# A change to a kernel

A Trainium2 kernel in Tile for eight cores. Each change is traced through the code before it is run; then its result is given, and at the end why.

## The inputs

From the reference program:

~~~python
kernel_name = 'mk_flamingo_gated_d1_seqx_r4_59e8da'
~~~

The reference program's inputs, by name, type and shape, before any split over the cores:

~~~text
x: bfloat16 [4, 512, 512]
fside_BxS2xS2_0: bfloat16 [4, 512, 512]
ctx_1024: bfloat16 [4, 512, 256]
g_xattn: bfloat16 [1]
g_ffn: bfloat16 [1]
L0_ffn_gate_w: bfloat16 [16, 512]
L0_ffn_w_gate: bfloat16 [16, 512, 352]
L0_ffn_w_up: bfloat16 [16, 512, 352]
L0_ffn_w_down: bfloat16 [16, 352, 512]
L0_ffn_ws_gate: bfloat16 [512, 704]
L0_ffn_ws_up: bfloat16 [512, 704]
L0_ffn_ws_down: bfloat16 [704, 512]
~~~

## The kernel

This version passes the check below. Parts that the changes do not touch are left out, as marked.

~~~python
import concourse.bass as bass
from concourse import mybir
from concourse.libnrt import ArmIdentity, get_dma_mask_from_physical
F32 = mybir.dt.float32
BF = mybir.dt.bfloat16
F16 = mybir.dt.float16
I32 = mybir.dt.int32
U32 = mybir.dt.uint32
U16 = mybir.dt.uint16
ALU = mybir.AluOpType
AF = mybir.ActivationFunctionType
AX = mybir.AxisListType
E = mybir.EngineType
GROUPS = [list(range(8))]
CORES = ("core_a", "core_b", "hbm")
PAIRS = ("core_a", "core_b")
EPS = 1e-6
LN_EPS = 1e-5
MAGIC = 1536.0
BIG = 2048.0
ROWS = 2304
MCH = [(0, 128), (128, 128), (256, 96)]
SCH = [(0, 128), (128, 128), (256, 128), (384, 128), (512, 128), (640, 64)]
def input_shard_spec():
    return {
        "x": (PAIRS, "hbm", None),
        "fside_BxS2xS2_0": (PAIRS, None, None),
        "ctx_1024": (PAIRS, None, None),
        "L0_ffn_w_gate": (CORES, None, None),
        "L0_ffn_w_up": (CORES, None, None),
        "L0_ffn_w_down": (CORES, None, None),
    }
def kernel(tc, ins, outs):
    nc = tc.nc
    V, S, G, T = nc.vector, nc.scalar, nc.gpsimd, nc.tensor
# ... lines 36 to 38 left out
    def after(ins_, *events):
        for e in events:
            tc.add_manual_dep(
                ins_.ins, e.ins.name,
                mybir.DependencyInfo(mybir.DependencyClass.Sync, mybir.DependencyReason.DATA),
                reason="load order",
            )
        return ins_
    with (
# ... lines 48 to 51 left out
        tc.psum_pool(name="ps", bufs=7) as pp,
        tc.psum_pool(name="fin", bufs=1) as fp,
        tc.manual_schedule(engines={E.PE, E.Activation, E.DVE, E.Pool, E.SP}),
    ):
        def st(shape, dt=F32, name=None, pool=None, **k):
            return (pool or sp).tile(shape, dt, name=name, **k)
        def ps(shape, dt=F32):
            return pp.tile(shape, dt, name="ps", tag="ps")
        def fl(t):
            return t[:].rearrange("p a b -> p (a b)")
# ... lines 62 to 79 left out
        xg = nc.dram_tensor("xg", [2560, 514], U16)
        wt = nc.dram_tensor("wt", [2560, 16], F16)
        yp = nc.dram_tensor("yp", [ROWS, 512], BF)
        e255d = nc.dram_tensor("e255d", [16, 512], BF)
# ... lines 84 to 86 left out
        m_all = st([128, 8, 32], F16, "m_all")
        parts = [st([128, 8, 256], BF, f"parts{q}") for q in range(4)]
        fin_all = [st([128, 8, 256], BF, f"fin_all{q}") for q in range(4)]
        zero = st([128, 1056], BF, "zero", cp)
        V.memset(zero[:, 0:512], 0.0)
# ... lines 92 to 94 left out
        def table(f):
            S.activation(warm[:], lneps[:], f)
# ... lines 97 to 106 left out
        V.tensor_scalar(out=id32[:], in0=iota_f[:], scalar1=col[:], scalar2=None, op0=ALU.is_equal)
        idb = st([128, 128], BF, "idb", cp)
        V.tensor_copy(idb[:], id32[:])
        id16 = st([128, 128], F16, "id16", cp)
        S.copy(id16[:], id32[:])
        hot = fp.tile([128, 512], F32, name="hot")
        def heat(n, cols=512):
            for _ in range(n):
                T.matmul(hot[:, 0:cols], zero[:, 0:128], zero[:, 0:cols], start=True, stop=True)
        heat(6)
        cc_ctx = tc.collective(
            replica_groups=GROUPS, sems=22,
            shared_outs=[amx_all[:], ama_all[:], wq[:], xg[:, :], wt[:, :], m_all[:], e255d[:, :]]
            + [t[:] for t in parts] + [t[:] for t in fin_all],
        )
        with cc_ctx as cc:
            sems = cc.sems
            def send(i, dst, src, **kind):
                return cc.remote_dma_broadcast_einops(dst, src, remote_sem=sems[i], **kind)
            def bcast(i, dst, src, **kind):
                inc = send(i, dst, src, **kind)
                return cc.wait_inc(sems[i], inc, acquire=[dst])
            def stats(src, j, mv):
                b6 = rp.tile([128, 6], F32, name="b6")
                V.bn_stats(out=b6[:], in_=src)
                V.bn_aggr(out=mv[:, j], in_=b6[:])
            def rowbc(colt, n, b=None, lo=0):
                b = b or ps([128, n, 128])
                for c in range(n):
                    T.transpose(b[:, lo + c], colt[:, lo + c:lo + c + 1].broadcast_to([128, 128]), id32[:])
                return b
# ... lines 138 to 159 left out
            def iota_part(i):
                G.tensor_scalar(out=iotaL[:, 32 * i:32 * i + 32], in0=iota_i[:, 32 * i:32 * i + 32].unsqueeze(2).broadcast_to([128, 32, 16]), scalar1=-BIG, scalar2=None, op0=ALU.add)
            iota_part(0)
            mv = st([128, 2, 2], F32, "mv")
# ... lines 164 to 184 left out
            V.tensor_tensor(out=ta[:, 0], in0=aw[:, 0], in1=aw[:, 1], op=ALU.max)
            V.tensor_reduce(out=amx[:, 0], in_=pT[0][:], axis=AX.X, op=ALU.max, apply_absolute_value=True)
            V.tensor_reduce(out=amx[:, 1], in_=pT[1][:], axis=AX.X, op=ALU.max, apply_absolute_value=True)
            got1 = bcast(0, amx_all[:], fl(amx), repeat="R p f -> S p R f")
            G.memset(zero[:, 512:1056], 0.0)
# ... lines 190 to 196 left out
            def colmax_t(t, n):
                p = ps([128, n, 128], BF)
                for c in range(n):
                    T.transpose(p[:, c], t[:, c * 128:(c + 1) * 128], idb[:])
                return p
            def colmax(p, n, name):
                m = st([128, n], F32, name + "m")
                V.tensor_reduce(out=m[:], in_=p[:], axis=AX.X, op=ALU.max, apply_absolute_value=True)
                m1 = st([128, n], F32, name + "m1")
                V.tensor_scalar(out=m1[:], in0=m[:], scalar1=EPS, scalar2=None, op0=ALU.max)
                r = st([128, n], F32, name + "r")
                V.reciprocal(r[:], m1[:])
                return r
# ... lines 210 to 221 left out
            for o in range(2):
                for c in range(4):
                    T.transpose(dp[:, o, c * 128:(c + 1) * 128], dw_sb[:, c, o * 128:(o + 1) * 128], idb[:])
            S.copy(dwT[:], dp[:])
            x1 = st([128, 2, 512], F32, "x1")
            adw, qb = [x1[:, o].bitcast(BF).rearrange("p (a b) -> p a b", a=4) for o in range(2)]
            heat(6)
            cdm = st([128, 2], F32, "cdm")
            def cd_max(o):
                V.tensor_reduce(out=cdm[:, o:o + 1], in_=dwT[:, o], axis=AX.X, op=ALU.max, apply_absolute_value=True)
            wsg = st([128, 4, 704], BF, "wsg", wp)
            sg_in = ins["L0_ffn_ws_gate"].rearrange("(c p) i -> p c i", p=128)
# ... lines 234 to 238 left out
            def load_expert(k, got=None):
                a = st([128, 4, 352], BF, f"wg{k}", wp)
                ld = nc.sync.dma_start(out=a[:], in_=ins["L0_ffn_w_gate"][k].rearrange("(c p) i -> p c i", p=128))
                if got is not None:
                    after(ld, got)
                b = st([128, 4, 352], BF, f"wu{k}", wp)
                nc.sync.dma_start(out=b[:], in_=ins["L0_ffn_w_up"][k].rearrange("(c p) i -> p c i", p=128))
                c = st([128, 3, 512], BF, f"wd{k}", wp)
                nc.sync.dma_start(out=c[:, 0:2], in_=ins["L0_ffn_w_down"][k, 0:256].rearrange("(c p) h -> p c h", p=128))
                nc.sync.dma_start(out=c[0:96, 2], in_=ins["L0_ffn_w_down"][k, 256:352])
                wg.append(a); wu.append(b); wd.append(c)
            load_expert(0)
            def smooth(mx, n, wr, name):
                pm = mx
                q = st([128, n], F32, name + "q")
                V.scalar_tensor_tensor(out=q[:], in0=pm[:], scalar=EPS, in1=wr[:], op0=ALU.max, op1=ALU.mult)
                s = st([128, n], F32, name + "s")
                S.activation(s[:], q[:], AF.Sqrt)
                s2 = st([128, n], F32, name + "s2")
                V.tensor_scalar(out=s2[:], in0=s[:], scalar1=EPS, scalar2=None, op0=ALU.max)
                r = st([128, n], F32, name + "r")
                V.reciprocal(r[:], s2[:])
                return s2, r
# ... lines 262 to 270 left out
            def scales(rm, sc, inv):
                V.tensor_scalar(out=sc, in0=rm, scalar1=EPS, scalar2=1.0 / 127.0, op0=ALU.max, op1=ALU.mult)
                V.reciprocal(inv, sc)
            def rowmax(mag, row, acc, n):
                junk = rp.tile([128, n], BF, name=f"junk{n}")
                V.tensor_tensor_reduce(out=junk[:], in0=mag, in1=row, scale=1.0, scalar=0.0, op0=ALU.mult, op1=ALU.max, accum_out=acc)
            def quant(src, inv, nk, eng=None):
                q = rp.tile([128, nk * 128], F16, name=f"q{nk}{eng is V}")
                if eng is V:
                    V.tensor_scalar(out=q[:], in0=src, scalar1=inv, scalar2=MAGIC, op0=ALU.mult, op1=ALU.add)
                else:
                    S.activation(q[:], src, AF.Copy, scale=inv, bias=MAGIC)
                p = ps([128, nk, 128], F16)
                for k in range(nk):
                    T.transpose(p[:, k], q[:, k * 128:(k + 1) * 128], id16[:])
                return p
            def evac(eng, dst, p):
                if eng is S:
                    S.activation(dst, p[:], AF.Copy, bias=-MAGIC)
                else:
                    V.tensor_scalar(out=dst, in0=p[:], scalar1=-MAGIC, scalar2=None, op0=ALU.add)
            ws = st([128, 2, 512], F32, "ws")
            xs = st([128, 2, 512], F32, "xs")
# ... lines 294 to 305 left out
            def mine(t, i):
                return t[:, bass.ds(par + 2 * i, 1)].rearrange("p o d -> p (o d)")
            def w_max(i):
                rowmax(mine(aw, i), fl(sb), w1_(wm, i), 512)
            def x_max(j):
                rowmax(ax[:, j], fl(rb), w1_(xm, j), 512)
            def sc_(rm, sc):
                V.tensor_scalar(out=sc, in0=rm, scalar1=EPS, scalar2=1.0 / 127.0, op0=ALU.max, op1=ALU.mult)
# ... lines 314 to 335 left out
            for arm in tc.SwitchCoreId([E.Pool], n=128):
# ... lines 337 to 339 left out
                back = get_dma_mask_from_physical(to.phys, arm.pa.phys)
                cc.remote_dma(wq[:, 1], wq[:, 0], remote_sem=sems[4], pid=to.pnc, routing_id=to.rid, dma_engine_mask=mask)
                gotp = cc.wait_inc(sems[4], bin(back).count("1"), acquire=[wq[:, 1]])
            xscb_p = rowbc(xsc, 2)
            xscb = st([128, 256], F32, "xscb")
# ... lines 345 to 349 left out
            table(AF.Silu)
            tg = st([128, 2], F32, "tg", cp)
            S.activation(tg[:], gx_sb[:], AF.Tanh)
            evac(V, xq(1), px1)
            evac(V, xq(0), px0)
# ... lines 355 to 372 left out
            def hid(o, i):
                V.scalar_tensor_tensor(out=hs[:, o, i], in0=hp[o, i][:], scalar=w1_(scales_of(o), i), in1=xscb[:], op0=ALU.mult, op1=ALU.mult)
                if i == 0:
                    S.activation(sg[:, o], hs[:, o, 0], AF.Silu)
            def unit(o):
                V.tensor_tensor(out=aT[:, o], in0=sg[:, o], in1=hs[:, o, 1], op=ALU.mult)
            def unit_max(o):
                V.tensor_reduce(out=ama[:, o:o + 1], in_=aT[:, o], axis=AX.X, op=ALU.max, apply_absolute_value=True)
            hid(0, 0)
            hid(1, 0)
# ... lines 383 to 395 left out
            for j in range(2):
                for c in range(4):
                    T.transpose(pxT[:, j, c], x_sb[:, j, c * 128:(c + 1) * 128], idb[:])
            table(AF.Sqrt)
            S.copy(gwT[:], pg[:])
            S.copy(xT, pxT[:])
            tmp3 = st([128, 4, 16], F32, "tmp3")
            def split3(eng, src, pieces, n, last=None):
                t = tmp3[:, 0:n]
                eng.tensor_copy(pieces[:, :, 0], src[:])
                eng.tensor_tensor(out=t, in0=src[:], in1=pieces[:, :, 0], op=ALU.subtract)
                eng.tensor_copy(pieces[:, :, 1], t)
                (last or eng).tensor_tensor(out=pieces[:, :, 2], in0=t, in1=pieces[:, :, 1], op=ALU.subtract)
            def sum3(out_, p):
                V.tensor_reduce(out=out_[:], in_=p[:].rearrange("p a s e -> p a e s"), axis=AX.X, op=ALU.add)
            gw3 = st([128, 4, 3, 16], BF, "gw3")
            split3(G, gwT, gw3, 4)
# ... lines 413 to 417 left out
            load_expert(1, gotp)
            wsd = st([128, 6, 512], BF, "wsd", wp)
            after(nc.sync.dma_start(out=wsd[:, 0:5], in_=ins["L0_ffn_ws_down"][0:640].rearrange("(c p) h -> p c h", p=128)), got2)
            nc.sync.dma_start(out=wsd[0:64, 5], in_=ins["L0_ffn_ws_down"][640:704])
            nc.sync.dma_start(out=xg[1024:1280].rearrange("(p j) d -> p (j d)", j=2), in_=zero[:, 0:1028].bitcast(U16))
            nc.sync.dma_start(out=wt[1024:1280].rearrange("(p j) d -> p (j d)", j=2), in_=zero[:, 0:32].bitcast(F16))
            yz = yp[:, :].rearrange("(q p j) d -> p q (j d)", p=128, j=2)
            def zero_rows(q0, q1):
                return nc.sync.dma_start(out=yz[:, q0:q1], in_=zero[:, 0:1024].unsqueeze(1).broadcast_to([128, q1 - q0, 1024]))
# ... lines 427 to 448 left out
            def ints(c):
                V.tensor_scalar(out=qb[:, c], in0=qd[:, c], scalar1=-MAGIC, scalar2=None, op0=ALU.add)
            def row_max(p, m):
                V.tensor_reduce(out=m, in_=p[:], axis=AX.X, op=ALU.max, apply_absolute_value=True)
            sp_ = rowbc(s3, 2)
            sp2 = rowbc(s3, 2)
            def ds_max(c):
                rowmax(adw[:, c], fl(sp_), dm[:, c:c + 1], 256)
            def sc_inv(c0, c1):
                sc_(dm[:, c0:c1], dsc[:, c0:c1])
                return lambda: V.reciprocal(dinv[:, c0:c1], dsc[:, c0:c1])
# ... lines 460 to 481 left out
            inv()
            V.tensor_scalar(out=dst[:], in0=dsc[:], scalar1=tg[:, 0:1], scalar2=None, op0=ALU.mult)
            row_max(pa_[1], am[:, 1:2])
            V.tensor_tensor(out=gs_[:], in0=gwT[:], in1=dst[:].unsqueeze(2).broadcast_to([128, 4, 16]), op=ALU.mult)
            dscb_p = rowbc(dst, 4)
            dscb = st([128, 512], F32, "dscb")
            qs = [qd[:, c] for c in range(4)] + [rp.tile([128, 256], F16, name="qa") for c in range(2)]
            tq = [ps([128, 2, 256], F16) for c in range(3)]
            def quant_q(n, eng):
                src, inv_ = (wsn[:, n], dinv[:, n:n + 1]) if n < 4 else (pa_[n - 4][:], ainv[:, n - 4:n - 3])
                if eng is V:
                    V.tensor_scalar(out=qs[n], in0=src, scalar1=inv_, scalar2=MAGIC, op0=ALU.mult, op1=ALU.add)
                else:
                    S.activation(qs[n], src, AF.Copy, scale=inv_, bias=MAGIC)
            def turn_q(n):
                for k in range(2):
                    T.transpose(tq[n // 2][:, k, (n % 2) * 128:(n % 2) * 128 + 128], qs[n][:, k * 128:(k + 1) * 128], id16[:])
# ... lines 499 to 532 left out
            ex = st([128, 2, 18], F32, "ex")
            rs2 = st([128, 2, 1], F32, "rs2")
            nb = st([128, 2], F32, "nb")
            hrs = st([128, 2], F32, "hrs")
            xb = st([128, 2, 512], BF, "xb")
            xcb = st([128, 2, 512], BF, "xcb")
            sq = st([128, 2, 512], BF, "sq")
            sum1 = st([128, 2], F32, "sum1")
# ... lines 541 to 555 left out
            def centered(j, lo=0, hi=512):
                V.scalar_tensor_tensor(out=xcb[:, j, lo:hi], in0=t1[:, j, lo:hi], scalar=mean[:, j:j + 1], in1=x_sb[:, j, lo:hi], op0=ALU.subtract, op1=ALU.add)
            def mean_x1(j):
                V.tensor_scalar(out=mean[:, j:j + 1], in0=sum1[:, j:j + 1], scalar1=1.0 / 512.0, scalar2=mv[:, j, 0:1], op0=ALU.mult, op1=ALU.add)
            def gather_x(j, lo=0, hi=512):
                return send(3, xg[1280 * j:1280 * j + 1024, lo:hi].rearrange("(r p) d -> r p d", r=8), xcb[:, j, lo:hi].bitcast(U16), repeat="R p f -> S R p f", local_sem=sems[14])
            V.scalar_tensor_tensor(out=t1[:, 0], in0=yp_[0][:], scalar=asc[:, 0:1], in1=dscb[:], op0=ALU.mult, op1=ALU.mult, accum_out=sum1[:, 0:1])
            S.activation(t1[:, 1], yp_[1][:], AF.Copy, scale=asc[:, 1:2])
# ... lines 564 to 573 left out
            for j in range(2):
                V.scalar_tensor_tensor(out=lg[:, j], in0=lg[:, j], scalar=asc[:, j:j + 1], in1=lgx[:, j], op0=ALU.mult, op1=ALU.add)
            centered(0, 256, 512)
            for j in range(2):
# ... lines 578 to 580 left out
            for e in range(2):
                V.tensor_tensor(out=o12[:, e], in0=iota_f[:, 0:16].unsqueeze(1).broadcast_to([128, 2, 16]), in1=i8[:, :, e:e + 1].broadcast_to([128, 2, 16]), op=ALU.is_equal)
            V.tensor_tensor(out=own[:], in0=o12[:, 0], in1=o12[:, 1], op=ALU.add)
            bcast(2, m_all[:], fl(own), repeat="R p f -> S p R f")
            inc += gather_x(0, 256, 512)
            def row_scale(j):
                S.activation(sd2[:, j:j + 1], var[:, j:j + 1], AF.Sqrt, bias=lneps[:], scale=1.0 / 512.0)
                V.reciprocal(rs2[:, j], sd2[:, j:j + 1])
            def normed(j):
                S.activation(xb[:, j], xcb[:, j], AF.Copy, scale=rs2[:, j])
                p = ps([128, 4, 128], BF)
                for c in range(4):
                    T.transpose(p[:, c], xb[:, j, c * 128:(c + 1) * 128], idb[:])
                return p
            V.tensor_copy(lgm[:, :, 16:18], m8[:, :, 0:2])
            S.activation(sq[:, 0], xcb[:, 0], AF.Square, accum_out=var[:, 0:1])
            row_scale(0)
            S.activation(sq[:, 1], t1[:, 1], AF.Copy, accum_out=sum1[:, 1:2])
# ... lines 599 to 607 left out
            pxb0 = normed(0)
            S.activation(sq[:, 1], xcb[:, 1], AF.Square, accum_out=var[:, 1:2])
            cnt = st([32, 1], F16, "cnt")
            ge = st([128, 2, 16], F32, "ge")
            lo = st([128, 2, 16], F16, "lo")
            R = st([128, 2, 16, 2], F16, "R")
            L = st([128, 2, 128, 16], F16, "L")
# ... lines 615 to 619 left out
            pcnt = ps([32, 1])
            T.matmul(pcnt[:], Mkf, ones[:, 0:1], start=True, stop=True)
            pos = ps([128, 2, 16])
            T.matmul(fl(pos), utri[:], Mkf, start=True, stop=False)
            T.matmul(fl(pos), nbig[:], Mkf, start=False, stop=False)
            V.tensor_copy(cnt[:], pcnt[:])
            T.matmul(fl(pos), cnt[:].broadcast_to([32, 128]), ut32[:], start=False, stop=True)
            heat(1)
            V.tensor_scalar(out=ge[:], in0=pos[:], scalar1=128.0 - BIG, scalar2=None, op0=ALU.is_ge)
            V.scalar_tensor_tensor(out=lo[:], in0=ge[:], scalar=-128.0, in1=pos[:], op0=ALU.mult, op1=ALU.add)
            row_scale(1)
            hc = S.copy(hiT[:, :, 0:128], pxb0[:])
            after(zero_rows(5, 7), hc)
            inc += send(3, xg[:, 512:514].rearrange("(j q) d -> j q d", j=2)[:, 0:1024].rearrange("j (r p) d -> r p j d", r=8), rs2[:].bitcast(U16), repeat="R p j f -> S R p j f", local_sem=sems[14])
            G.tensor_tensor(out=R[:, :, :, 1], in0=vc[:].unsqueeze(1).broadcast_to([128, 2, 16]), in1=ge[:], op=ALU.mult)
            G.tensor_tensor(out=R[:, :, :, 0], in0=vc[:].unsqueeze(1).broadcast_to([128, 2, 16]), in1=R[:, :, :, 1], op=ALU.subtract)
            pi_ = ps([128, 2, 32, 2])
            pi = [pi_[:, k] for k in range(2)]
            def slots(k, i):
                V.tensor_tensor(out=L[:, k, :, i:i + 8], in0=iotaL[:, :, i:i + 8], in1=lo[:, k, i:i + 8].unsqueeze(1).broadcast_to([128, 128, 8]), op=ALU.is_equal)
# ... lines 640 to 642 left out
            def locate(k, lo_=0, hi_=16):
                for i in range(lo_, hi_):
                    T.matmul(pi[k], L[:, k, :, i], R[:, k, i].unsqueeze(1).broadcast_to([128, 32, 2]), start=(i == 0), stop=(i == 15))
            def index(k):
                V.tensor_scalar(out=idx[:, k], in0=pi[k][:, 0], scalar1=1024.0, scalar2=None, op0=ALU.add)
            def rows(k):
                V.scalar_tensor_tensor(out=spare[:, k], in0=pi[k][:, 0], scalar=0.0, in1=dump[:], op0=ALU.is_equal, op1=ALU.mult)
                V.scalar_tensor_tensor(out=row[:, k], in0=pi[k][:, 0], scalar=1024.0, in1=spare[:, k], op0=ALU.add, op1=ALU.add)
            def gather(k, *hhs):
                for hh in hhs or (0, 1):
                    last_gather[0] = G.indirect_dma_start(out=xe[:, k, hh], out_offset=None, in_=xg[:, :],
                                         in_offset=bass.IndirectOffsetOnAxis(ap=idx[:, k, hh:hh + 1], axis=0))
            aS = st([128, 6, 256], BF, "aS")
            wvb = st([128, 2, 80], BF, "wvb")
            G.memset(wvb[:], 0.0)
            def up_mm(wt, xT, o, n, p=None):
                p = p if p is not None else ps([128, 256])
                for k in range(4):
                    T.matmul(p[0:n], wt[:, k, o:o + n], xT[:, k], start=(k == 0), stop=(k == 3))
                return p
            def up_act(dst, pgt, put, n):
                gs = rp.tile([128, 256], F32, name="gs")
                S.activation(gs[0:n], pgt[0:n], AF.Silu)
                V.tensor_tensor(out=dst, in0=gs[0:n], in1=put[0:n], op=ALU.mult)
            def up_half(wt, o, n, j, p):
                t = slice(j * 128, j * 128 + 128)
                for k in range(4):
                    T.matmul(p[0:n, t], wt[:, k, o:o + n], hiT[:, k, t], start=(k == 0), stop=(k == 3))
            def up_piece(wt_g, wt_u, xT, dst, o, n):
                up_act(dst, up_mm(wt_g, xT, o, n), up_mm(wt_u, xT, o, n), n)
            def shared(m):
                o, n = SCH[m]
                up_piece(wsg, wsu, hiT, aS[0:n, m], o, n)
            def weigh(k):
                for hh in (1, 0):
                    G.indirect_dma_start(out=xw[:, k, hh], out_offset=None, in_=wt[:, :],
                                         in_offset=bass.IndirectOffsetOnAxis(ap=idx[:, k, hh:hh + 1], axis=0))
            sh = [ps([128, 2, 256]) for m in range(2)]
            up_half(wsg, 0, 128, 0, sh[0][:, 0])
            up_half(wsu, 0, 128, 0, sh[0][:, 1])
            locate(0, 0, 8)
            pxb1 = normed(1)
            locate(0, 8, 16)
            slots(1, 0)
            index(0)
            V.tensor_copy(hiT[:, :, 128:256], pxb1[:])
            table(AF.Silu)
            V.tensor_scalar(out=hrs[:], in0=rs2[:, :, 0], scalar1=0.5, scalar2=None, op0=ALU.mult)
            V.scalar_tensor_tensor(out=nb[:], in0=m8[:, :, 0], scalar=-1.0, in1=hrs[:], op0=ALU.mult, op1=ALU.mult)
            for j in range(2):
                S.activation(th[:, j], lgm[:, j], AF.Tanh, bias=nb[:, j:j + 1], scale=hrs[:, j:j + 1])
            up_half(wsg, 128, 128, 0, sh[1][:, 0])
            up_half(wsu, 128, 128, 0, sh[1][:, 1])
            for m in range(2):
                up_half(wsg, 128 * m, 128, 1, sh[m][:, 0])
                up_half(wsu, 128 * m, 128, 1, sh[m][:, 1])
            slots(1, 8)
            locate(1)
            cc.wait_inc(sems[3], inc, acquire=[xg[:, :]])
            gather(0)
            rz = st([128, 2], F32, "rz")
            w12 = st([128, 2, 2, 16], F32, "w12")
            wown = st([128, 2, 16], F16, "wown")
            ew = st([128, 2, 2], F32, "ew")
            V.tensor_scalar(out=ex[:], in0=th[:], scalar1=-1.0, scalar2=1.0, op0=ALU.mult, op1=ALU.add)
            V.reciprocal(ex[:], ex[:])
            V.scalar_tensor_tensor(out=fl(ex), in0=fl(th), scalar=1.0, in1=fl(ex), op0=ALU.add, op1=ALU.mult)
            V.tensor_reduce(out=z[:], in_=ex[:, :, 0:16], axis=AX.X, op=ALU.add)
            up_act(aS[:, 0], sh[0][:, 0], sh[0][:, 1], 128)
            index(1)
            gather(1, 0)
            after(zero_rows(7, 9), last_gather[0])
            V.reciprocal(rz[:], z[:])
            V.tensor_tensor(out=ew[:], in0=ex[:, :, 16:18], in1=rz[:].unsqueeze(2).broadcast_to([128, 2, 2]), op=ALU.mult)
            for e in range(2):
                G.tensor_tensor(out=w12[:, e], in0=o12[:, e], in1=ew[:, :, e:e + 1].broadcast_to([128, 2, 16]), op=ALU.mult)
            G.tensor_tensor(out=wown[:], in0=w12[:, 0], in1=w12[:, 1], op=ALU.add)
            incw = send(15, wt[:, :].rearrange("(j q) d -> j q d", j=2)[:, 0:1024].rearrange("j (r p) d -> r p j d", r=8), wown[:], repeat="R p j f -> S R p j f")
            gather(1, 1)
            cc.wait_inc(sems[15], incw, acquire=[wt[:, :]])
            for k in range(2):
                weigh(k)
            sh += [ps([128, 2, 256])]
            up_mm(wsg, hiT, 256, 128, sh[2][:, 0])
            up_half(wsu, 256, 128, 1, sh[2][:, 1])
            xeT = st([128, 2, 4, 256], BF, "xeT")
            aE = st([128, 2, 3, 256], BF, "aE")
            eo = st([128, 2, 2, 512], BF, "eo")
            e255 = st([128, 2, 512], BF, "e255")
            wsl = st([128, 2, 2], F32, "wsl")
            def scale(k, hh):
                rows_ = xe[:, k, hh, 0:512].bitcast(BF)
                V.tensor_scalar(out=rows_, in0=rows_, scalar1=xe[:, k, hh, 512:514].bitcast(F32), scalar2=None, op0=ALU.mult)
            def turn(k, hh, eng):
                p = ps([128, 4, 128], BF)
                for c in range(4):
                    T.transpose(p[:, c], xe[:, k, hh, c * 128:(c + 1) * 128].bitcast(BF), idb[:])
                if eng is S:
                    S.copy(xeT[:, k, :, hh * 128:(hh + 1) * 128], p[:])
                else:
                    V.tensor_copy(xeT[:, k, :, hh * 128:(hh + 1) * 128], p[:])
            def slot_w(k):
                V.tensor_copy(wsl[:, k], xw[:, k, :, bass.ds(pid * 2 + k, 1)])
            def gate_up(k, m):
                o, n = MCH[m]
                up_piece(wg[k], wu[k], xeT[:, k], aE[0:n, k, m], o, n)
            def down_e(k, hh):
                p = ps([128, 512])
                for m, (o, n) in enumerate(MCH):
                    T.matmul(p[:], aE[0:n, k, m, hh * 128:(hh + 1) * 128], wd[k][0:n, m], start=(m == 0), stop=(m == 2))
                if hh:
                    S.activation(eo[:, k, 1], p[:], AF.Copy, scale=wsl[:, k, 1:2])
                else:
                    V.tensor_scalar(out=eo[:, k, 0], in0=p[:], scalar1=wsl[:, k, 0:1], scalar2=None, op0=ALU.mult)
                return p
            def scatter(k):
                prev = None
                for hh in (1, 0):
                    sc = G.indirect_dma_start(out=yp[:, :], out_offset=bass.IndirectOffsetOnAxis(ap=row[:, k, hh:hh + 1], axis=0),
                                              in_=eo[:, k, hh], in_offset=None, **({"compute_op": ALU.add} if k == 1 else {}))
                    if prev is not None:
                        tc.declare_no_dep(sc.ins, prev.ins, reason="rows of one expert are distinct")
                    prev = sc
            def half_mm(p, w, o, n, hh, x=0):
                t = slice(hh * 128, hh * 128 + 128)
                for k in range(4):
                    T.matmul(p[0:n, t], w[:, k, o:o + n], xeT[:, x, k, t], start=(k == 0), stop=(k == 3))
            ep = [ps([128, 2, 256]) for m in range(2)]
            early = [(t[:, 0], t[:, 1]) for t in ep]
            r00 = xe[:, 0, 0, 0:512].bitcast(BF)
            p00 = [ps([128, 2, 128], BF) for h in range(2)]
            for h in range(2):
                V.tensor_scalar(out=r00[:, 256 * h:256 * h + 256], in0=r00[:, 256 * h:256 * h + 256], scalar1=xe[:, 0, 0, 512:514].bitcast(F32), scalar2=None, op0=ALU.mult)
                for c in range(2 * h, 2 * h + 2):
                    T.transpose(p00[h][:, c - 2 * h], r00[:, c * 128:(c + 1) * 128], idb[:])
            up_half(wsu, 256, 128, 0, sh[2][:, 1])
            V.tensor_copy(xeT[:, 0, 0:2, 0:128], p00[0][:])
            V.tensor_copy(xeT[:, 0, 2:4, 0:128], p00[1][:])
            scale(0, 1)
            half_mm(early[0][0], wg[0], *MCH[0], 0)
            half_mm(early[0][1], wu[0], *MCH[0], 0)
            turn(0, 1, V)
            up_act(aS[:, 1], sh[1][:, 0], sh[1][:, 1], 128)
            half_mm(early[1][0], wg[0], *MCH[1], 0)
            half_mm(early[1][1], wu[0], *MCH[1], 0)
            for m in range(2):
                for p, w in zip(early[m], (wg[0], wu[0])):
                    half_mm(p, w, *MCH[m], 1)
                if m == 0:
                    scale(1, 0)
                up_act(aE[:, 0, m], *early[m], 128)
            scale(1, 1)
            gate_up(0, 2)
            turn(1, 0, S)
            turn(1, 1, V)
            slot_w(0)
            rows(0)
            pA = down_e(0, 1)
            down_e(0, 0)
            scatter(0)
            up_act(aS[:, 2], sh[2][:, 0], sh[2][:, 1], 128)
            rows(1)
            gate_up(1, 0)
            gate_up(1, 1)
            S.copy(e255[96:128, 0], pA[96:128])
            slot_w(1)
            pB = {(hh, c): ps([128, 256]) for hh in (1, 0) for c in range(2)}
            o2, n2 = MCH[2]
            g2, u2, s2b = ps([128, 256]), ps([128, 256]), st([128, 256], F32, "s2b")
            def part(hh, *ms):
                for m in ms:
                    o, n = MCH[m]
                    for c in range(2):
                        T.matmul(pB[hh, c][:], aE[0:n, 1, m, hh * 128:(hh + 1) * 128], wd[1][0:n, m, c * 256:(c + 1) * 256], start=(m == 0), stop=(m == 2))
            def act2(hh):
                t = slice(hh * 128, hh * 128 + 128)
                S.activation(s2b[0:n2, t], g2[0:n2, t], AF.Silu)
            def mul2(hh):
                t = slice(hh * 128, hh * 128 + 128)
                V.tensor_tensor(out=aE[0:n2, 1, 2, t], in0=s2b[0:n2, t], in1=u2[0:n2, t], op=ALU.mult)
            def scaled(hh):
                S.activation(eo[:, 1, hh, 0:256], pB[hh, 0][:], AF.Copy, scale=wsl[:, 1, hh:hh + 1])
                V.tensor_scalar(out=eo[:, 1, hh, 256:512], in0=pB[hh, 1][:], scalar1=wsl[:, 1, hh:hh + 1], scalar2=None, op0=ALU.mult)
            half_mm(g2, wg[1], o2, n2, 1, 1)
            half_mm(u2, wu[1], o2, n2, 1, 1)
            act2(1)
            mul2(1)
            part(1, 0, 1)
            half_mm(g2, wg[1], o2, n2, 0, 1)
            act2(0)
            part(1, 2)
            scaled(1)
            half_mm(u2, wu[1], o2, n2, 0, 1)
            mul2(0)
            part(0, 0, 1, 2)
            scaled(0)
            for c in range(2):
                S.copy(e255[96:128, 1, c * 256:(c + 1) * 256], pB[1, c][96:128])
            scatter(1)
            Mm = st([128, 8, 32], F16, "Mm")
            V.tensor_tensor(out=Mm[:], in0=m_all[:], in1=prevm[:, bass.ds(pid * 8, 8)].unsqueeze(2).broadcast_to([128, 8, 32]), op=ALU.mult)
            ms = st([128, 16], F32, "ms")
            V.tensor_reduce(out=ms[:], in_=Mm[:].rearrange("p r (j e) -> p e r j", j=2), axis=AX.XY, op=ALU.add)
            msh = st([128, 16], F16, "msh")
            V.tensor_copy(msh[:], ms[:])
            for m in (3, 4, 5):
                shared(m)
            pe = ps([128, 2, 16])
            for j in range(2):
                T.matmul(pe[:, j], ones[:], msh[:], start=True, stop=False)
                if j == 1:
                    T.matmul(pe[:, j], ones[:], own[:, 0], start=False, stop=False)
                T.matmul(pe[:, j], utri[:], own[:, j], start=False, stop=True)
            V.scalar_tensor_tensor(out=wvb[:, :, 64:80], in0=pe[:], scalar=256.0, in1=wown[:], op0=ALU.is_ge, op1=ALU.mult)
            inc5 = send(5, e255d[:, :].rearrange("(r k) d -> r (k d)", k=2).unsqueeze(0), e255[127:128].rearrange("p k d -> p (k d)"), repeat="R p f -> S p R f")
            quarters = [(j, h) for j in range(2) for h in range(2)]
            G.tensor_tensor(out=x1[:, 0], in0=t1[:, 0], in1=x_sb[:, 0], op=ALU.add)
            def exchange(q, lo=0, hi=128, sem=None):
                j, h = quarters[q]
                src = yp[1280 * j:1280 * j + 1024, 256 * h:256 * h + 256].rearrange("(s p) f -> s p f", p=128)[:, lo:hi]
                return send(sem or 6 + q, parts[q][lo:hi], src, rearrange="R S p f -> S p R f", local_sem=sems[14])
            inc6 = [exchange(0), exchange(1), 0, 0, 0]
            inc2 = exchange(2, 0, 64)
            cc.wait_inc(sems[5], inc5, acquire=[e255d[:, :]])
            nc.sync.dma_start(out=wsd[64:80, 5], in_=e255d[:, :])
            fin = [ps([128, 256]) for q in range(4)]
            def down(q):
                j, h = quarters[q]
                cs = slice(256 * h, 256 * h + 256)
                for m in range(5):
                    T.matmul(fin[q][:], aS[:, m, j * 128:(j + 1) * 128], wsd[:, m, cs], start=(m == 0), stop=False)
            def late(q):
                j, h = quarters[q]
                T.matmul(fin[q][:], aS[0:80, 5, j * 128:(j + 1) * 128], wsd[0:80, 5, 256 * h:256 * h + 256], start=False, stop=False)
            down(0)
            pv = ps([80, 2, 128], BF)
            for j in range(2):
                T.transpose(pv[:, j], wvb[:, j], idb[:])
            V.tensor_copy(aS[64:80, 5].rearrange("p (j t) -> p j t", j=2), pv[64:80])
            V.tensor_tensor(out=x1[:, 1], in0=t1[:, 1], in1=x_sb[:, 1], op=ALU.add)
            down(1)
            for q in range(2):
                late(q)
            rows_all = slice(0, 128)
            def presum(q, n, t):
                V.tensor_tensor(out=parts[q][t, 2 * n - 8:n], in0=parts[q][t, 2 * n - 8:n], in1=parts[q][t, n:8], op=ALU.add)
            def combine(q, n, t):
                for r in range(n):
                    T.matmul(fin[q][t], idb[t, t], parts[q][t, r], start=False, stop=(r == n - 1))
            def arrive(q, t):
                second = q == 3 and t.start
                cc.wait_inc(sems[21 if second else 6 + q], inc6[4 if second else q], acquire=[parts[q][t]])
            def finish(q, t):
                j, h = quarters[q]
                V.scalar_tensor_tensor(out=fin_all[q][t, 0], in0=fin[q][t], scalar=tg[t, 1:2], in1=x1[t, j, 256 * h:256 * h + 256], op0=ALU.mult, op1=ALU.add)
            def rest(i):
                if i == 0:
                    inc6[2] = inc2 + exchange(2, 64, 128)
                    inc6[3] = exchange(3, 0, 64)
                else:
                    inc6[4] = exchange(3, 64, 128, 21)
            def pieces(q, k, mask):
                if (q, k) == (1, 1) and bin(mask).count("1") == 8:
                    return [(64, 80), (80, 96), (96, 112), (112, 120), (120, 128)]
                return [(64 * k, 64 * k + 64)]
            def deliver(*qs):
                for arm in tc.SwitchCoreId([E.Pool, E.SP], n=128):
                    me = arm.logical % 8
                    base = arm.logical - me
                    dst0 = ArmIdentity(phys[base], n=128).pa
                    sent = 0
                    if qs[0] == 0 and not me:
                        for i in range(2):
                            rest(i)
                    for q in qs:
                        j, h = quarters[q]
                        for k in range(2):
                            sem = sems[10 + q] if k == 0 else sems[16 + q]
                            half = slice(64 * k, 64 * k + 64)
                            if me:
                                mask = get_dma_mask_from_physical(arm.pa.phys, dst0.phys)
                                for lo, hi in pieces(q, k, mask):
                                    sent += bin(mask).count("1")
                                    cc.remote_dma(fin_all[q][lo:hi, me], fin_all[q][lo:hi, 0], remote_sem=sem, pid=dst0.pnc, routing_id=dst0.rid, dma_engine_mask=mask, local_sem=sems[20])
                            else:
                                masks = [get_dma_mask_from_physical(ArmIdentity(phys[base + i], n=128).pa.phys, arm.pa.phys) for i in range(1, 8)]
                                cc.wait_inc(sem, sum(bin(m).count("1") * len(pieces(q, k, m)) for m in masks), acquire=[fin_all[q][half]])
                                nc.sync.dma_start(out=out[:].rearrange("b (r j p) d -> j p (b r) d", r=2, j=2)[j, half, :, 256 * h:256 * h + 256], in_=fin_all[q][half])
                        if me and q < 2:
                            rest(q)
                    if me:
                        cc.wait_inc(sems[20], sent, acquire_for_writing=[fin_all[q][:] for q in qs], block_collective=qs[-1] == 3)
            def whole(q, n, t=rows_all):
                arrive(q, t)
                presum(q, n, t)
                combine(q, n, t)
                finish(q, t)
            whole(0, 6)
            down(2)
            late(2)
            whole(1, 6)
            deliver(0, 1)
            down(3)
            late(3)
            whole(2, 6)
            top, bottom = slice(0, 64), slice(64, 128)
            arrive(3, top)
            presum(3, 6, top)
            combine(3, 6, top)
            arrive(3, bottom)
            presum(3, 6, bottom)
            finish(3, top)
            combine(3, 6, bottom)
            finish(3, bottom)
            deliver(2, 3)
            cc.wait_inc(sems[14], 10 * G.remote_dma_broadcast_local_sem_inc, acquire_for_writing=[yp[:, :], xcb[:], rs2[:]], block_collective=True)
~~~

## The check

Each version is built for the chip and then run in the instruction-level simulator with its race detector on. The run must end, and the outputs must be finite and agree with the reference within bounds. A version can fail by a data race, a semaphore race, a deadlock, NaN or inf, wrong values, a read of memory that it has not written, or a refusal by the build. The simulator fills memory that was never written with NaN and refuses most reads of bytes that still belong to an earlier tile. Tile gives a tile its slot at its first write; tiles of one tag take their slots in the order in which the code first writes them, while other ready work may be reordered; a deadlock over slots is found when the kernel is built.

## Change 1, to the kernel above

~~~diff
--- before.py
+++ after.py
@@ -866,6 +866,7 @@
             cc.wait_inc(sems[5], inc5, acquire=[e255d[:, :]])
             nc.sync.dma_start(out=wsd[64:80, 5], in_=e255d[:, :])
             fin = [ps([128, 256]) for q in range(4)]
+            low = {t: ps([128, 256]) for t in (0, 64)}
             def down(q):
                 j, h = quarters[q]
                 cs = slice(256 * h, 256 * h + 256)
@@ -873,7 +874,7 @@
                     T.matmul(fin[q][:], aS[:, m, j * 128:(j + 1) * 128], wsd[:, m, cs], start=(m == 0), stop=False)
             def late(q):
                 j, h = quarters[q]
-                T.matmul(fin[q][:], aS[0:80, 5, j * 128:(j + 1) * 128], wsd[0:80, 5, 256 * h:256 * h + 256], start=False, stop=False)
+                T.matmul(fin[q][:], aS[0:80, 5, j * 128:(j + 1) * 128], wsd[0:80, 5, 256 * h:256 * h + 256], start=False, stop=(q == 3))
             down(0)
             pv = ps([80, 2, 128], BF)
             for j in range(2):
@@ -887,19 +888,21 @@
             def presum(q, n, t):
                 V.tensor_tensor(out=parts[q][t, 2 * n - 8:n], in0=parts[q][t, 2 * n - 8:n], in1=parts[q][t, n:8], op=ALU.add)
             def combine(q, n, t):
+                acc = low[t.start] if q == 3 else fin[q]
                 for r in range(n):
-                    T.matmul(fin[q][t], idb[t, t], parts[q][t, r], start=False, stop=(r == n - 1))
+                    T.matmul(acc[t], idb[t, t], parts[q][t, r], start=(q == 3 and r == 0), stop=(r == n - 1))
             def arrive(q, t):
                 second = q == 3 and t.start
                 cc.wait_inc(sems[21 if second else 6 + q], inc6[4 if second else q], acquire=[parts[q][t]])
             def finish(q, t):
                 j, h = quarters[q]
-                V.scalar_tensor_tensor(out=fin_all[q][t, 0], in0=fin[q][t], scalar=tg[t, 1:2], in1=x1[t, j, 256 * h:256 * h + 256], op0=ALU.mult, op1=ALU.add)
+                V.scalar_tensor_tensor(out=fin_all[q][t, 0], in0=(low[t.start] if q == 3 else fin[q])[t], scalar=tg[t, 1:2], in1=x1[t, j, 256 * h:256 * h + 256], op0=ALU.mult, op1=ALU.add)
             def rest(i):
                 if i == 0:
                     inc6[2] = inc2 + exchange(2, 64, 128)
-                    inc6[3] = exchange(3, 0, 64)
+                    inc6[3] = exchange(3, 0, 32)
                 else:
+                    inc6[3] = 2 * exchange(3, 32, 64)
                     inc6[4] = exchange(3, 64, 128, 21)
             def pieces(q, k, mask):
                 if (q, k) == (1, 1) and bin(mask).count("1") == 8:
@@ -944,7 +947,12 @@
             deliver(0, 1)
             down(3)
             late(3)
-            whole(2, 6)
+            arrive(2, rows_all)
+            presum(2, 6, rows_all)
+            combine(2, 6, rows_all)
+            x13 = x1[:, 1, 256:512]
+            V.scalar_tensor_tensor(out=x13, in0=fin[3][:], scalar=tg[:, 1:2], in1=x13, op0=ALU.mult, op1=ALU.add)
+            finish(2, rows_all)
             top, bottom = slice(0, 64), slice(64, 128)
             arrive(3, top)
             presum(3, 6, top)
@@ -955,4 +963,4 @@
             combine(3, 6, bottom)
             finish(3, bottom)
             deliver(2, 3)
-            cc.wait_inc(sems[14], 10 * G.remote_dma_broadcast_local_sem_inc, acquire_for_writing=[yp[:, :], xcb[:], rs2[:]], block_collective=True)
+            cc.wait_inc(sems[14], 11 * G.remote_dma_broadcast_local_sem_inc, acquire_for_writing=[yp[:, :], xcb[:], rs2[:]], block_collective=True)
~~~

### Trace

1. The diff, hunk by hunk.
 - Hunk 1 adds `low = {t: ps([128, 256]) for t in (0, 64)}`: two more tiles of tag "ps", 1 KiB per partition each, padded to one bank.
 - Hunk 2: `late` closes its group for q == 3.
 - Hunk 3: `combine` and `finish` use `low[t.start]` for q == 3, and `combine` opens a group there at r == 0.
 - Hunk 4, `rest`: exchange 3 top goes out as rows 0:32 and 32:64, the second part from `rest(1)`; `inc6[3]` becomes twice one increment. This touches sems[9] and sems[14].
 - Hunk 5: `whole(2, 6)` is unrolled; between its combine and its finish stands a DVE op that folds `fin[3]` into `x1[:, 1, 256:512]`.
 - Hunk 6: the last wait on sems[14] goes from 10 to 11 units.

2. PSUM slots. Pool "ps" has 7 banks and "fin" has 1 (`hot`), 8 in all. PE program order of first writes in the tail: `down(0)` writes fin[0], then pv, then `down(1)` fin[1], `down(2)` fin[2], `down(3)` fin[3], `combine(3, 6, top)` low[0], `combine(3, 6, bottom)` low[64]. That is 7 tiles, so even with none released they fit in 7 slots. Does an earlier tile still hold a slot when these are reached? The tiles of `shared(3..5)` are read by `up_act`, pe by the `wvb` op, and pB by `scaled` and the `e255` copies. All those readers stand earlier in the code and wait for nothing in this tail. No cycle over slots arises.

3. Keys and shapes. `low` has keys 0 and 64. `top.start` is 0 and `bottom.start` is 64. For q = 0, 1, 2 the conditional picks `fin[q]` and never indexes `low`. `acc[t]` is [64, 256] fp32 at partition 0 or 64; lhsT `idb[t, t]` is 64×64 starting at that same partition, and rhs `parts[3][t, r]` is 64×256 there. The operands have not moved; only the output bank has. N = 256 fits one bank.

4. Accumulation flags. For q = 3, n = 6: r = 0 has start=True, r = 1..4 neither flag, r = 5 stop=True. The Trainium skill's page on PSUM says that a first matmul clears the written-bits over the bank in the quadrants it writes and overwrites there. For low[0] those are quadrants 0 and 1, for low[64] quadrants 2 and 3 of another bank. No second group is open in either, so no bits are lost. For q below 3, start is `(False and ...)`, thus False, as needed on top of `down`/`late`. `fin[3]` runs m = 0 with start, m = 1..4, then `late(3)` with stop=True, and nothing is added to it later. For q = 0..2 `late` keeps stop=False and `combine` closes at r = 5.

5. Is any part of low read unwritten? `finish(3, top)` reads `low[0][0:64]`, written by six matmuls on 0:64. `finish(3, bottom)` reads `low[64][64:128]`, likewise. The unwritten halves are never read.

6. Values of quarter 3. Quarter index 3 is (j, h) = (1, 1), hence x1[:, 1, 256:512], which is exactly `x13`. Before: tg·(shared + experts) + x1. Now: x13 = tg·fin[3] + x1, then fin_all = tg·low + x13. These are equal up to fp32 rounding. `presum(3, 6, t)` adds sources 6 and 7 into 4 and 5, and combine sums 0..5: 8 sources, each once.

7. Could the in-place fold spoil quarter 2? `finish(2, rows_all)` reads x1[:, 1, 0:256], disjoint from 256:512. Was x1[:, 1] written first? `V.tensor_tensor(out=x1[:, 1], ...)` precedes `down(1)`, on DVE, and Tile tracks that dependency. The fold's output and in1 are the same access pattern, element for element; in0 is its only PSUM tensor, the scalar is [128, 1] fp32, and the output is fp32 SBUF. Legal for VectorE.

8. Ordering of the new DVE op. It waits for `late(3)`, which stands on PE before `combine(2, ...)`. `late(3)` needs `wsd[64:80, 5]` and `aS[64:80, 5]`, already needed by `late(0)`. Nothing in that chain waits for DVE's later `finish(2)`, so DVE cannot block itself. The fold reads fin[3]'s bank while PE may write fin[2] or low[0]: different tiles, hence different banks. With low split, `finish(3, top)` also reads a bank that the bottom matmuls do not write.

9. Semaphore 9. `send(sem or 6 + q, ...)` gives 9 for both `exchange(3, 0, 32)` and `exchange(3, 32, 64)`. Both are 32 rows by 8 sources by 256 columns, with the same rearrange, so their increments are equal by construction. `arrive(3, top)` has `t.start == 0`, so `second` is falsy and it waits on sems[9] for `inc6[3]`. Could that count be stale? Every arm calls both rest(0) and rest(1): arm 0 loops i = 0, 1; the other arms call `rest(q)` for q = 0 and q = 1. The last assignment is therefore 2·inc, made before `arrive(3, top)` is traced. The full total requires both parts from every sender, so it cannot be met by one part alone. The two parts fill parts[3][0:32] and [32:64], the acquired half.

10. Does the later send of rows 32:64 create a cycle across cores? In an arm with me ≠ 0, `rest(1)` follows the delivery of quarter 1, which needs `arrive(1)`; that needs exchange(1), sent by all before any switch. In arm 0 both rests precede the waits. Bottom's exchange already goes out at this point, and `arrive(2)` and `arrive(3)` stand after the switch. No core's rest(1) depends on another core's rest(1).

11. Semaphore 14. Exchanges formerly: 0, 1, 2 in two parts, 3 in two parts: six sends. Now 3 has three parts: seven. The other four units of the old 10 come from the `gather_x` calls and the rs2 send, some of them in omitted lines, none changed. Each send counts `remote_dma_broadcast_local_sem_inc`, so 10 + 1 = 11 matches. Sends from `rest` occur exactly once in each core's arm.

12. Forecast. The riskiest new access is the top half of parts[3], filled by two sends on one semaphore. It is closed by `inc6[3] = 2 * exchange(3, 32, 64)` together with the wait in `arrive`. The extra two banks come to exactly seven, and the group flags open and close correctly. The remaining doubt is whether the broadcast helper, whose body is not printed, takes a 32-row piece as it does a 64-row one. No fault is found on the printed lines, so the version is expected to pass.

Verdict before the run: it passes the check (chance of passing: 86 in 100).

### Result

The version passed the check.

## Why change 1 passed

A near version failed with a semaphore race:

~~~text
concourse.bass_interp.WorkerRaceCondition: Worker process crashed during simulation: 1 (exit code 1)
[cut]
~~~

From that version to this one:

~~~diff
--- before.py
+++ after.py
@@ -964,3 +964,3 @@
             finish(3, bottom)
             deliver(2, 3)
-            cc.wait_inc(sems[14], 10 * G.remote_dma_broadcast_local_sem_inc, acquire_for_writing=[yp[:, :], xcb[:], rs2[:]], block_collective=True)
+            cc.wait_inc(sems[14], 11 * G.remote_dma_broadcast_local_sem_inc, acquire_for_writing=[yp[:, :], xcb[:], rs2[:]], block_collective=True)
~~~

The easiest place to break is the count on `sems[14]`. Every push that passes `local_sem=sems[14]` raises it on the sender, and one wait at the end collects them all.

The passing kernel pushed exchanges 0 and 1 whole and 2 and 3 in two parts each: six units. Its constant of 10 leaves four, among them the printed `gather_x(0, 256, 512)` and the `rs2` send. The change turns `exchange(3, 0, 64)` into `exchange(3, 0, 32)` and `exchange(3, 32, 64)`, so exchanges add seven, and `11 * G.remote_dma_broadcast_local_sem_inc` covers all eleven.

The near version differs only in that constant. With 10, one send's increments are announced by no wait: the kernel's end waits only for announced counts, and the wait can be met by different mixes of eleven sends. That is a semaphore race. The message is cut and names no pair, but the only line that differs is this wait on `sems[14]`.

The deciding rule, a wait must count every DMA increment on its semaphore that is ordered neither after the wait nor after the increments it counts, comes from the code and the detector's settled behaviour. The Trainium skill's DMA page gives the related hazard that completions of one transfer in flight can fill another's count.

The other changed count, `inc6[3] = 2 * exchange(3, 32, 64)` on `sems[9]`, matches its two pushes.

On a chip. No chip run of this version is shown, and a pass in the simulator leaves that open.

The trace in hindsight. The forecast was right. Step 11 decided it: seven exchange units plus four others make 11. Its four others rest partly on left-out lines, reached as 10 minus 6; the two results support that total.

Step 1 is false at "Hunk 4, `rest`": `rest` stands in the third hunk, and the diff has five, not six. Step 10 is false at "sent by all before any switch": the `SwitchCoreId([E.Pool], n=128)` of the `wq` transfer comes earlier; exchange(1) precedes only the switch in `deliver`.

The doubt in step 12, whether a 32-row piece is accepted, is settled by the pass, as is the slot order of the two `low` tiles in step 2.

To carry over. When a change splits one broadcast push into two, recount every semaphore the push raises, the sender's `local_sem` as well as the receivers', and compare each total with the constant in its wait.
